# A change to a kernel

A Trainium2 kernel in raw Bass for eight cores. Each change is traced through the code before it is run; then its result is given, and at the end why.

## The inputs

From the reference program:

~~~python
kernel_name = 'mk_macaron_d1_jaxref_1024_dc22c5'
~~~

The reference program's inputs, by name, type and shape, before any split over the cores:

~~~text
L0_attn_x: float32 [2, 8192, 1024]
L0_attn_w_disp: float32 [1024, 256]
L0_attn_b_disp: float32 [256]
L0_attn_w_val: float32 [1024, 1024]
L0_attn_b_val: float32 [1024]
L0_attn_rel_pos_emb: float32 [32, 16]
L0_attn_w_state: float32 [16, 16]
L0_attn_b_state: float32 [16]
L0_attn_w_strain: float32 [16, 16]
L0_attn_b_strain: float32 [16]
L0_attn_w_state_i: float32 [16, 16]
L0_attn_w_state_j: float32 [16, 16]
L0_attn_w_pos: float32 [16, 16]
L0_attn_w_bond_out: float32 [16, 1]
L0_attn_b_bond_out: float32 [1]
L0_attn_w_damage: float32 [16, 16]
L0_attn_b_damage: float32 [16]
L0_attn_w_damage_out: float32 [16, 1]
L0_attn_b_damage_out: float32 [1]
L0_attn_w_cproj: float32 [1024, 1024]
L0_attn_b_cproj: float32 [1024]
L0_ffn_W1: float32 [1024, 4096]
L0_ffn_b1: float32 [4096]
L0_ffn_quantum_phases: float32 [4096]
L0_ffn_quantum_weights_real: float32 [4096]
L0_ffn_quantum_weights_imag: float32 [4096]
L0_ffn_W2: float32 [4096, 1024]
L0_ffn_b2: float32 [1024]
~~~

## The kernel

This version passes the check below. Parts that the changes do not touch are left out, as marked.

~~~python
import math
import numpy as np
import concourse.bass as bass
import concourse.mybir as mybir
from concourse.bass import AP
from concourse.bass_utils import run_bass_kernel_spmd
F32 = mybir.dt.float32
F32R = mybir.dt.float32r
AF = mybir.ActivationFunctionType
AL = mybir.AluOpType
AX = mybir.AxisListType
B, T, C = 2, 8192, 1024
NH, BD, HS, DELTA = 16, 16, 64, 32
DFF = 4096
NCORE = 8
TC = 2048
NCHUNK, CH = 4, 512
NJT, JT = 4, 128
HB, HALO = 64, 62
XS = HB + CH
QS = XS // 2
TCOL = HALO + CH
KC = C // 128
NU = 32
SLOT = 7 * 512
SROW = NH * 128
EPS = 1e-5
NEG = -1.0e30
TWOPI, PI, HPI = 2.0 * math.pi, math.pi, math.pi / 2.0
_CACHE = {}
class Marks:
    def __init__(self, nc, table, known):
        self.nc, self.table, self.known, self.sems, self.now = nc, table, known, {}, {}
    def sem(self, name):
        if name not in self.sems:
            self.sems[name] = self.nc.alloc_semaphore("s_" + name)
        return self.sems[name]
    def up(self, name, point=0, by=1):
        self.now[name] = self.now.get(name, 0) + by
        self.table[name, point] = self.now[name]
        return self.sem(name), by
    def dma(self, name, point=0):
        return self.up(name, point, 16)
    def at(self, name, point=0):
        return self.sem(name), self.table[name, point] if self.known else 1
    def last(self, name):
        return self.sem(name), self.now[name]
UNITS = ([("f1", 0, r) for r in range(4)] + [("f1", 1, r) for r in range(4)]
# ... lines 49 to 52 left out
B11, T3, B21, B22, T1, T2, T4 = range(7)
B12 = T3
def program(nc, M):
    up, dma, at = M.up, M.dma, M.at
    din = {}
    def DI(name, shape):
        din[name] = nc.dram_tensor(name, list(shape), F32, kind="ExternalInput")
        return din[name]
    xT = DI("xT", (C, 128 + TC))
# ... lines 62 to 66 left out
    for nm in ("bd_state", "bd_strain", "bd_damage", "bd_si", "bd_sj"):
        DI(nm, (128, 128))
    DI("master_bond", (128, 35))
    DI("master_dmg", (128, 35))
    DI("perm", (128, 256))
    DI("relpeT", (BD, DELTA))
    DI("wpos", (BD, 128))
    for nm in ("theta_t", "wreal_t", "wimag_t", "b1_t"):
        DI(nm, (128, 32))
    DI("b2_t", (128, 8))
    DI("bdisp_t", (128, 2))
    DI("bval_t", (128, 8))
    DI("bcproj_t", (128, 8))
    for nm in ("bstate_rep", "bstrain_rep", "bdmg_rep", "bdmgout_rep", "bbond_rep"):
        DI(nm, (128, 1))
    DI("iden", (128, 128))
    DI("invc", (NCHUNK, 128, TCOL - 31))
    DI("qmask", (128, HALO))
    DI("expmask", (128, 124))
    out_d = nc.dram_tensor("out", [C, TC], F32, kind="ExternalOutput")
    scratch = nc.dram_tensor("scratch", [NJT * 128 * SROW], F32, kind="Internal")
    sb = {}
    def SA(name, cols, parts=128):
        sb[name] = nc.alloc_sbuf_tensor(name, [parts, cols], F32)
        return sb[name].ap()
    x_b = SA("x_b", KC * XS)
# ... lines 93 to 95 left out
    mast_b = SA("mast_b", 35)
    mast_d = SA("mast_d", 35)
    perm_s = SA("perm_s", 256)
    iden_s = SA("iden_s", 128)
    bd_s = SA("bd_s", 5 * 128)
    ones_r = nc.alloc_sbuf_tensor("ones_r", [128, 128], F32R).ap()
    ones_f = SA("ones_f", 128)
    kq = SA("kq", 32)
    th = SA("th", 32)
    b1h = SA("b1h", 32)
    b2h = SA("b2h", 8)
    bdisps = SA("bdisps", 2)
    bvalc = SA("bvalc", 8)
    bcpcol = SA("bcpcol", 8)
    bstater = SA("bstater", 1)
    bstrainr = SA("bstrainr", 1)
    bdmgr = SA("bdmgr", 1)
    bdmgor = SA("bdmgor", 1)
    bbondr = SA("bbondr", 1)
    e_rep = SA("e_rep", 32)
    qmask_s = SA("qmask_s", HALO)
    expmask_s = SA("expmask_s", 124)
    tr_th, tr_wi, tr_s, tr_c, tr_m = (SA("tr%d" % i, 32) for i in range(5))
    wpos_s = SA("wpos_s", 128, parts=16)
    relpe_s = SA("relpe_s", 32, parts=16)
    lnt = SA("lnt", 3 * QS)
    sums = SA("sums", 64)
    ARENA = 32256
# ... lines 124 to 128 left out
    O_Q, O_LNB, O_H, O_SIN = 0, 4 * 4 * QS, 8064, 10368
    O_MEAN, O_RSTD = 13824, 13824 + XS
    O_S1, O_S5, O_U2, O_U3 = (14976 + i * QS for i in range(4))
    O_ACTS = (16128, 24192)
    O_PRE_B, O_PRE_D, O_ACT_B, O_ACT_D = 0, 2048, 4096, 6144
    O_DISP, O_SQ, O_INVC = 0, 2 * TCOL, 4 * TCOL
    O_WTM, O_WSH = (0, 2048), (4096, 6144)
    O_VAL, O_VALS, O_XN, O_SIG = 8192, 12288, 16384, 16384
    O_ATT, O_QB, O_PB, O_RB = 20992, 25088, 26236, 27384
    O_ST, O_EX, O_BV, O_WBL = 28532, (19456, 19968), 29680, (30704, 31216)
    O_EST = (28532, 18432, 29044, 18944)
    def ar(off, n):
        return arena[:, off:off + n]
    def ar_r(off, n):
        return arena_r[:, off:off + n]
    def grid(name, width, off, *dims):
        return AP(sb[name], off, [[width, 128]] + [list(d) for d in dims])
    def agrid(off, *dims):
        return grid("arena", ARENA, off, *dims)
    def agrid_r(off, *dims):
        return grid("arena_r", ARENA, off, *dims)
    ps = [nc.alloc_psum_tensor("ps%d" % i, [128, 512], F32).ap() for i in range(8)]
    def half_of(key):
        return QS if key[0] in ("a", "ln1", "ln2") and key[1] == 0 else CH // 2
    def x_off(key, kk):
        return kk * XS + (0 if half_of(key) == QS else HB)
    def x_of(key, kk):
        o = x_off(key, kk)
        return x_b[:, o:o + 2 * half_of(key)]
    def x_main(kk):
        return x_b[:, kk * XS + HB:(kk + 1) * XS]
    def xn_of(key, kk):
        o = O_XN + x_off(key, kk)
        return ar(o, 2 * half_of(key))
    def xn_main(kk):
        return ar(O_XN + kk * XS + HB, CH)
    def lnb(kk, which, n):
        return ar_r(O_LNB + kk * 2 * XS + which * XS, n)
    def slot_of(p, g):
        return (g + (NU if p[0] == "a" else 0)) % 3
    def set_of(p, g):
        if p[0] == "a":
            return 4 * ((g + 1) % 2)
        return 4 * (((g + 1) if g >= 28 and p[1] < NCHUNK - 1 else g) % 2)
    def before(p, g):
        return (p, g - 1) if g > 0 else (("b", p[1] - 1), NU - 1) if p[0] == "a" and p[1] else None
    def hidden(p, g):
        f, b, r = UNITS[g]
        return O_H + (r % 2) * 2 * XS
    def rhs(p, g, typ, kt):
        nh = half_of(p)
        f, b, r = UNITS[g]
        base = O_Q if f == "f1" else O_ACTS[b % 2]
        return ar(base + typ * 4 * QS + kt * nh, nh)
    def f1_index(b, r):
        return UNITS.index(("f1", b, r))
    def sh3(off, at0, n, shift=0):
        return agrid(off + at0 + shift, (TCOL, 2), (1, n))
    def halves(off):
        return agrid(off, (CH, 2), (1, CH))
    def val(j, lo, n):
        return ar(O_VAL + j * C + lo, n)
    def vals(j, lo, n):
        return ar(O_VALS + j * C + lo, n)
    def wblock(off, n):
        return wr[:, off:off + n]
    BD_STATE, BD_STRAIN, BD_DAMAGE, BD_SI, BD_SJ = (
        bd_s[:, i * 128:(i + 1) * 128] for i in range(5))
    QPR = ((BD_STATE, O_QB), (BD_STRAIN, O_PB), (BD_DAMAGE, O_RB))
    W_DISP = 3584
    W_VAL = [5632 + 512 * i for i in range(10)] + [512 * i for i in range(6)]
    W_CP = [2048, 3584, 4608, 5632, 6656, 7680, 8704, 9728]
    CONSTS = [
        (tr_th, "theta_t"), (kq, "wreal_t"), (tr_wi, "wimag_t"), (b1h, "b1_t"), (b2h, "b2_t"),
        (wpos_s, "wpos"), (relpe_s, "relpeT"), (bstrainr, "bstrain_rep"),
        (iden_s, "iden"), (perm_s, "perm"), (mast_b, "master_bond"), (mast_d, "master_dmg"),
        (BD_STATE, "bd_state"), (BD_STRAIN, "bd_strain"), (BD_DAMAGE, "bd_damage"),
        (BD_SI, "bd_si"), (BD_SJ, "bd_sj"),
        (bdisps, "bdisp_t"), (bvalc, "bval_t"), (bcpcol, "bcproj_t"), (bstater, "bstate_rep"),
        (bdmgr, "bdmg_rep"), (bdmgor, "bdmgout_rep"), (bbondr, "bbond_rep"),
        (qmask_s, "qmask"), (expmask_s, "expmask"),
    ]
    ORDER = (0, 2, 1, 3)
    VT = [(n, j) for n in range(2) for j in range(NJT)]
    VBANK = (0, 1, 3, 1, 3, 0, 2, 0)
    def val_steps(d):
        d0, first = (0, 16) if d < 16 else (16, 40)
        lo = min(24, -(-24 * (d - d0) // 15))
        hi = min(24, -(-24 * (d - d0 + 1) // 15))
        return [((first + k) // 8, (first + k) % 8) for k in range(lo, hi)]
    VAL_END = [max([d for d in range(DELTA) if (t, KC - 1) in val_steps(d)], default=-1)
               for t in range(8)]
    def cast_on_act(key, kk):
        return (key[0] == "ln1" and key[1] > 0) or (key[0] == "ln2" and kk < 6)
    def tensor_program(pe):
        def stats(key, kks, base):
            nh = half_of(key)
            for kk in kks:
                pe.wait_ge(*at("cast_a" if cast_on_act(key, kk) else "cast_d", (key, kk)))
                for half in range(2):
                    pe.matmul(ps[base + half][:, 0:nh], ones_r,
                              lnb(kk, 0, 2 * nh)[:, half * nh:(half + 1) * nh],
                              start=(kk == 0), stop=(kk == KC - 1))
                pe.wait_ge(*at("square", (key, kk)))
                for half in range(2):
                    mm = pe.matmul(ps[base + 2 + half][:, 0:nh], ones_r,
                                   lnb(kk, 1, 2 * nh)[:, half * nh:(half + 1) * nh],
                                   start=(kk == 0), stop=(kk == KC - 1))
                mm.then_inc(*up("sums", (key, kk)))
        def unit(p, g):
# ... lines 239 to 241 left out
            def product(a, typ, bank, opens, signal):
                for kt in range(4):
                    mm = pe.matmul(ps[bank][:, 0:nh], wr[:, w0 + a * 512 + kt * 128:
                                                         w0 + a * 512 + (kt + 1) * 128],
                                   rhs(p, g, typ, kt), start=(opens and kt == 0),
                                   stop=(kt == 3), skip_group_check=not opens)
                mm.then_inc(*up(signal, (p, g)))
            def activations(typ):
                if first:
                    ln = ("ln1" if p[0] == "a" else "ln3", p[1])
                    pe.wait_ge(*at("xn", (ln, typ)))
            pe.wait_ge(*at("w%d" % slot_of(p, g), (p, g)))
            if f == "f2":
                pe.wait_ge(*at("act_t", (p, f1_index(b, 3))))
            if p[0] == "a" and p[1] == 0 and g < 2:
                if g == 1:
                    pe.wait_ge(*at("stat_read", (("ln1", 0), 1)))
# ... lines 259 to 262 left out
            elif p[0] == "b" and g == 1:
                pe.wait_ge(*at("stat_read", (("ln3", p[1]), 1)))
            elif set_of(p, g) != set_of(p, g - 2):
# ... lines 266 to 268 left out
                else:
                    pe.wait_ge(*at("stat_read", (("ln1", p[1] + 1), 1)))
# ... lines 271 to 309 left out
        def estimates(c, j):
            if j >= 2:
                pe.wait_ge(*at("shifted", (c, j - 2)))
            else:
                pe.wait_ge(*at("logit", (c, 3)))
            for i in range(4):
                mm = pe.matmul(ps[j % 2][:, i * 128:(i + 1) * 128],
                               ar(O_EST[i] + j * 128, 128),
                               perm_s[:, (i // 2) * 128:(i // 2 + 1) * 128], start=True, stop=True)
            mm.then_inc(*up("est_mm", (c, j)))
        def turn(c, j, q):
            pe.wait_ge(*at("rd%d%d" % (j % 2, q), (c, j)))
            if (j, q) >= (0, 2):
                jj, qq = (j, q - 2) if q >= 2 else (j - 1, q + 2)
                pe.wait_ge(*at("wbl", (c, jj, qq)))
            for i in range(4):
                tr = pe.transpose(ps[2 + q % 2][:, i * 128:(i + 1) * 128],
                                  ar(O_WSH[j % 2] + (4 * q + i) * 128, 128), iden_s)
            tr.then_inc(*up("sh_t", (c, j, q)))
        def banded(c, j, q):
# ... lines 330 to 344 left out
            mm.then_inc(*up("band_mm", (c, j, q)))
        pe.wait_ge(*at("dve_setup"))
        stats(("ln1", 0), range(KC), 0)
        pe.wait_ge(*at("consts", "all"))
        pe.matmul(ps[7][:, 0:32], wpos_s, relpe_s, start=True, stop=True).then_inc(*up("epos_mm"))
        for c in range(NCHUNK):
            p, key = ("a", c), ("ln2", c)
# ... lines 352 to 457 left out
    def vector_program(v):
        def done(op):
            op.then_inc(*up("dve_step", "s"))
            v.wait_ge(*M.last("dve_step"))
        def combine_weights(p, g):
            w0 = slot_of(p, g) * SLOT
            def blk(i):
                return wr[:, w0 + i * 512:w0 + (i + 1) * 512]
            v.wait_ge(*at("w%d" % slot_of(p, g), (p, g)))
            done(v.tensor_add(blk(S1), blk(S3), blk(A22)))
            v.tensor_sub(blk(S3), blk(A11), blk(S3))
            done(v.tensor_sub(blk(S2), blk(S1), blk(A11)))
            v.tensor_sub(blk(S4), blk(A12), blk(S2)).then_inc(*up("s_done", (p, g)))
        def statistics(key, half, base):
            nh = half_of(key)
            mean, rstd = ar(O_MEAN + half * nh, nh), ar(O_RSTD + half * nh, nh)
            ta, tb = lnt[:, half * QS:half * QS + nh], lnt[:, 2 * QS:2 * QS + nh]
            v.wait_ge(*at("sums", (key, KC - 1)))
            done(v.tensor_copy(mean, ps[base + half][:, 0:nh]))
            done(v.tensor_mul(ta, mean, mean))
            op = v.scalar_tensor_tensor(ta, ps[base + 2 + half][:, 0:nh], EPS, ta, AL.add,
                                        AL.subtract)
            op.then_inc(*up("stat_read", (key, half)))
            v.wait_ge(*at("stat_read", (key, half)))
            v.wait_ge(*at("root", (key, half)))
            done(v.reciprocal(rstd, rstd))
            done(v.tensor_mul(tb, ta, rstd))
            done(v.tensor_mul(tb, tb, rstd))
            done(v.tensor_scalar(tb, tb, -0.5, 1.5, AL.mult, AL.add))
            done(v.tensor_mul(rstd, rstd, tb))
        def normalise(key, typ):
            nh, half, k0 = half_of(key), typ % 2, 4 * (typ // 2)
            q = agrid(O_Q + typ * 4 * QS, (nh, 4), (1, nh))
            src = q if key[0] == "ln1" else grid(
                "x_b", KC * XS, x_off(key, k0) + half * nh, (XS, 4), (1, nh))
            mean = agrid(O_MEAN + half * nh, (0, 4), (1, nh))
            rstd = agrid(O_RSTD + half * nh, (0, 4), (1, nh))
            done(v.tensor_sub(q, src, mean))
            v.tensor_mul(q, q, rstd).then_inc(*up("xn", (key, typ if typ != B12 else "b12")))
            v.wait_ge(*M.last("xn"))
        def combine_xn(key, typ):
            nh = half_of(key)
            def blk(t):
                return ar(O_Q + t * 4 * QS, 4 * nh)
            if typ == T1:
                op = v.tensor_sub(blk(T1), blk(B12), blk(B11))
            elif typ == T2:
                op = v.tensor_sub(blk(T2), blk(B22), blk(T1))
            elif typ == T3:
                op = v.tensor_sub(blk(T3), blk(B22), blk(B12))
            else:
                op = v.tensor_sub(blk(T4), blk(B21), blk(T2))
            op.then_inc(*up("xn", (key, typ)))
            v.wait_ge(*M.last("xn"))
        def ln_piece(key, i, base):
            if i == 0:
                statistics(key, 0, base)
                normalise(key, B11)
                statistics(key, 1, base)
            elif i == 1:
                normalise(key, B12)
                combine_xn(key, T1)
            elif i == 2:
                normalise(key, B22)
                combine_xn(key, T2)
                combine_xn(key, T3)
            else:
                normalise(key, B21)
                combine_xn(key, T4)
        def cast(key, kk):
            n = 2 * half_of(key)
            v.tensor_copy(lnb(kk, 0, n), x_of(key, kk)).then_inc(*up("cast_d", (key, kk)))
        def hidden_tail(p, g):
            f, b, r = UNITS[g]
            n, h = 2 * half_of(p), hidden(p, g)
            for i in range(2):
                m = 8 * b + r + 4 * i
                v.wait_ge(*at("sin", (p, g, i)))
                hv = ar(h + i * XS, n)
                v.scalar_tensor_tensor(hv, ar(O_SIN + i * XS, n), kq[:, m:m + 1], hv, AL.mult,
                                       AL.add).then_inc(*up("z", (p, g, i)))
        def combine_acts(p, g):
            f, b, r = UNITS[g]
            nh = half_of(p)
            def tile(t):
                return ar(O_ACTS[b % 2] + t * 4 * QS + r * nh, nh)
            v.wait_ge(*at("relu", (p, g, 1)))
            done(v.tensor_sub(tile(T1), tile(B12), tile(B11)))
            v.tensor_sub(tile(T3), tile(B22), tile(B12))
            done(v.tensor_sub(tile(T2), tile(B22), tile(T1)))
            v.tensor_sub(tile(T4), tile(B21), tile(T2)).then_inc(*up("act_t", (p, g)))
        def unit(p, g):
# ... lines 550 to 572 left out
            if f == "f1":
# ... lines 574 to 577 left out
                v.wait_ge(*at("p4", (p, g)))
                v.tensor_add(ar(h + XS, nh), u2, ps[s + 3][:, 0:nh]).then_inc(
                    *up("dve_out", (p, g)))
                return
            oa, ob = 2 * r, 2 * r + 1
            xa, xb = x_of(p, oa), x_of(p, ob)
            x11, x12, x21, x22 = xa[:, 0:nh], xa[:, nh:2 * nh], xb[:, 0:nh], xb[:, nh:2 * nh]
            def accumulate(x, src, o, last=True):
                if b == 0 and last:
                    return v.scalar_tensor_tensor(x, src, b2h[:, o:o + 1], x, AL.add, AL.add)
                return v.tensor_add(x, src, x)
            if b == 0 and p[0] == "a":
                for o in (oa, ob):
                    v.wait_ge(*at("xb%d" % o, p[1]))
            x1221 = grid("x_b", KC * XS, x_off(p, oa) + nh, (XS - nh, 2), (1, nh))
            op = v.tensor_add(x1221, agrid(O_U2, (0, 2), (1, nh)), x1221)
# ... lines 594 to 602 left out
        done(v.memset(ones_f, 1.0 / C))
        v.tensor_copy(ones_r, ones_f).then_inc(*up("dve_setup"))
        key = ("ln1", 0)
        for kk in range(KC):
            v.wait_ge(*at("xq%d" % (kk // 4), 0))
            v.tensor_copy(agrid_r(O_LNB + kk * 2 * XS, (QS, 2), (1, QS)),
                          agrid(O_Q + (kk // 4) * 8 * QS + (kk % 4) * QS, (4 * QS, 2), (1, QS))
                          ).then_inc(*up("cast_d", (key, kk)))
        v.wait_ge(*at("consts", "all"))
# ... lines 612 to 616 left out
        for c in range(NCHUNK):
# ... lines 618 to 624 left out
            for half in range(2):
                statistics(key, half, 4)
            for kk in range(KC):
                done(v.tensor_sub(xn_of(key, kk), x_of(key, kk), ar(O_MEAN, 2 * nh)))
                v.tensor_mul(xn_of(key, kk), xn_of(key, kk), ar(O_RSTD, 2 * nh)).then_inc(
                    *up("xn2", (c, kk)))
            v.wait_ge(*at("sums", (key, KC - 1)))
            if c == 0:
                for mi in range(2):
                    v.wait_ge(*at("disp_mm", ("h", mi)))
                    v.tensor_scalar_add(ar(O_DISP + mi * TCOL, HALO), ps[2 + mi][:, 0:HALO],
                                        bdisps[:, mi:mi + 1]).then_inc(
                        *up("disp_done", ("h", mi)))
            for mi in range(2):
# ... lines 639 to 744 left out
            def attended(j):
                for half in range(2):
                    v.wait_ge(*at("band_mm", (c, j, 2 * half + 1)))
                    v.tensor_add(
                        agrid(O_ATT + half * 4 * CH + j * 128, (CH, 4), (1, 128)),
                        ps[4 + (j % 2) * 2 + half].rearrange("p (k t) -> p k t", k=4),
                        bvalc[:, half * 4:(half + 1) * 4][:, :, None].broadcast_to([128, 4, 128])
                    ).then_inc(*up("att", (c, j, half)))
# ... lines 753 to 774 left out
    def scalar_program(a):
        def square(key, kk, src):
            n = 2 * half_of(key)
            dst = lnb(kk, 1, n)
            if key[0] == "ln1":
                nh = n // 2
                dst = agrid_r(O_LNB + kk * 2 * XS + XS, (nh, 2), (1, nh))
            a.activation(dst, src, AF.Square).then_inc(*up("square", (key, kk)))
        def roots(key):
            nh = half_of(key)
            for half in range(2):
                a.wait_ge(*at("stat_read", (key, half)))
                a.activation(ar(O_RSTD + half * nh, nh), lnt[:, half * QS:half * QS + nh],
                             AF.Sqrt).then_inc(*up("root", (key, half)))
        def q_tile(key, kk):
            nh = half_of(key)
            return agrid(O_Q + (kk // 4) * 8 * QS + (kk % 4) * nh, (4 * QS, 2), (1, nh))
        def ln_in(key, kk):
            if key[0] == "ln1":
                nh = half_of(key)
                a.wait_ge(*at("xq%d" % (kk // 4), key[1]))
                a.copy(agrid_r(O_LNB + kk * 2 * XS, (nh, 2), (1, nh)),
                       q_tile(key, kk)).then_inc(*up("cast_a", (key, kk)))
                square(key, kk, q_tile(key, kk))
            else:
# ... lines 800 to 804 left out
        def unit(p, g):
# ... lines 806 to 822 left out
            if tail:
                ph = half_of(prev[0])
                for i in range(2):
                    m = 8 * pb + pr + 4 * i
                    a.wait_ge(*at("z", (*prev, i)))
                    a.activation(agrid(O_ACTS[pb % 2] + i * 8 * QS + pr * ph, (4 * QS, 2), (1, ph)),
                                 agrid(h + i * XS, (ph, 2), (1, ph)), AF.Relu,
                                 bias=b1h[:, m:m + 1], scale=0.5).then_inc(*up("relu", (*prev, i)))
            a.wait_ge(*at("p5", (p, g)))
            if prev is not None:
                a.wait_ge(*at("c22", prev))
            a.copy(ar(O_S5, nh), ps[s + 2][:, 0:nh]).then_inc(*up("snap5", (p, g)))
            if f == "f1":
                a.wait_ge(*at("p2", (p, g)))
                a.copy(ar(hidden(p, g), nh), ps[s][:, 0:nh]).then_inc(*up("c11", (p, g)))
        for kk in range(KC):
            a.wait_ge(*at("xq%d" % (kk // 4), 0))
            square(("ln1", 0), kk, q_tile(("ln1", 0), kk))
        roots(("ln1", 0))
        for i, (dst, src) in enumerate(((tr_s, tr_s), (tr_c, tr_c))):
            a.wait_ge(*at("trig_arg", i))
            a.activation(dst, src, AF.Sin).then_inc(*up("trig", i))
        a.wait_ge(*at("trig_done"))
        for c in range(NCHUNK):
# ... lines 847 to 866 left out
            def val_out(t):
                n, j = VT[t]
                a.wait_ge(*at("val_mm", (c, t)))
                a.copy(val(j, n * 512, 512), ps[VBANK[t]]).then_inc(*up("val_out", (c, t)))
            def bond_out(i):
                a.wait_ge(*at("logit_mm", (c, 15 if i % 2 == 0 else 31)))
                a.activation(ar(O_EST[i], CH), ps[i], AF.Identity,
                             bias=bbondr).then_inc(*up("bond_out", (c, i)))
# ... lines 875 to 926 left out
    def sync_program(sp):
        def load_unit(p, g):
            f, b, r = UNITS[g]
            if p[0] == "b" and g < 3:
                sp.wait_ge(*at("cp_mm", (p[1], (0, 2, 6)[g])))
            elif g >= 3:
                sp.wait_ge(*at("p4", (p, g - 3)))
            elif p[1] > 0:
                sp.wait_ge(*at("p4", (("b", p[1] - 1), 29 + g)))
            s = slot_of(p, g)
            sp.dma_start(wblock(s * SLOT, 2048), (w1u if f == "f1" else w2u)[4 * b + r]).then_inc(
                *dma("w%d" % s, (p, g)))
        def load_wval(c, i):
            n, kk = i // 8, i % 8
            sp.dma_start(wblock(W_VAL[i], 512),
                         wval[kk * 128:(kk + 1) * 128, n * 512:(n + 1) * 512]).then_inc(
                *dma("wv%d" % i, c))
        def load_wcp(c, mo):
            sp.dma_start(wblock(W_CP[mo], 1024), wcpre[mo]).then_inc(*dma("wcp%d" % mo, c))
        for g in range(3):
            load_unit(("a", 0), g)
        for dst, key in CONSTS:
            sp.dma_start(dst, din[key].ap()).then_inc(*dma("consts", "all"))
        for c in range(NCHUNK):
            p = ("a", c)
            for g in range(3 if c == 0 else 0, NU):
                load_unit(p, g)
            sp.wait_ge(*at("p4", (p, 29)))
            sp.dma_start(wblock(W_DISP, 2048), wdispT.ap()).then_inc(*dma("wdisp", c))
            for i in range(16):
                if i == 3:
                    sp.wait_ge(*at("p4", (p, 30)))
                elif i == 10:
                    sp.wait_ge(*at("p4", (p, 31)))
# ... lines 961 to 992 left out
            def scr_out(j):
                sp.wait_ge(*at("w_norm", (c, j)))
                sp.dma_start(AP(scratch, j * 128 * SROW, [[SROW, 128], [1, SROW]]),
                             ar(O_WTM[j % 2], SROW)).then_inc(*dma("wr%d" % j, c))
            def scr_in(j):
                sp.wait_ge(*at("wr%d" % j, c))
                for q in range(4):
                    if j >= 2:
                        sp.wait_ge(*at("sh_t", (c, j - 2, q)))
                    sp.dma_start(ar(O_WSH[j % 2] + q * 512, 512),
                                 AP(scratch, j * 128 * SROW + q * 512,
                                    [[64 * SROW, 2], [SROW - 1, 64], [1, 512]])).then_inc(
                        *dma("rd%d%d" % (j % 2, q), (c, j)))
# ... lines 1006 to 1015 left out
    def gpsimd_program(g):
        def done(op):
            op.then_inc(*up("pool_step", "s"))
            g.wait_ge(*M.last("pool_step"))
        def range_reduce(buf):
            for _ in range(7):
                done(g.tensor_scalar(tr_m, buf, PI, -TWOPI, AL.is_gt, AL.mult))
                done(g.tensor_add(buf, buf, tr_m))
                done(g.tensor_scalar(tr_m, buf, -PI, TWOPI, AL.is_lt, AL.mult))
                done(g.tensor_add(buf, buf, tr_m))
        def load_q(c):
            nh = half_of(("ln1", c))
            t0 = 128 + c * CH - (HB if c == 0 else 0)
            for typ in (B11, B12, B21, B22):
                g.dma_start(agrid(O_Q + typ * 4 * QS, (nh, 4), (1, nh)),
                            AP(xT, (typ // 2) * 512 * (128 + TC) + t0 + (typ % 2) * nh,
                               [[128 + TC, 128], [128 * (128 + TC), 4], [1, nh]])).then_inc(
                    *dma("xq%d" % (typ // 2), c))
        load_q(0)
        for kk in range(KC):
            g.dma_start(x_of(("a", 0), kk), xT[kk * 128:(kk + 1) * 128, 128 - HB:128 + CH]
                        ).then_inc(*dma("xb%d" % kk, 0))
        g.wait_ge(*at("consts", "all"))
        done(g.tensor_copy(tr_s, tr_th))
        range_reduce(tr_s)
        g.tensor_scalar_add(tr_c, tr_th, HPI).then_inc(*up("trig_arg", 0))
        g.wait_ge(*at("trig_arg", 0))
        range_reduce(tr_c)
        done(g.tensor_scalar_mul(th, b1h, 0.1))
        g.tensor_add(th, th, tr_th).then_inc(*up("trig_arg", 1))
        g.wait_ge(*at("trig_arg", 1))
        range_reduce(th)
# ... lines 1048 to 1084 left out
def build_nc():
    if "nc" not in _CACHE:
        table = {}
        for known in (False, True):
            nc = bass.Bass("TRN2", target_bir_lowering=False)
            program(nc, Marks(nc, table, known))
        _CACHE["nc"] = nc
    return _CACHE["nc"]
def kernel(**inputs):
    ii = {k: np.asarray(v) for k, v in inputs.items()}
    x = ii["L0_attn_x"]
    def blockdiag(w):
        bd = np.zeros((128, 128), np.float32)
        for h in range(8):
            bd[h * BD:(h + 1) * BD, h * BD:(h + 1) * BD] = w
        return bd
    def units(w, halves):
        u = np.empty((16, 128, 4, 4, 128), np.float32)
        for i in range(16):
            (ca, cb), (ra, rb) = halves(i)
            for q, (col, rows) in enumerate(((ca, ra), (ca, rb), (cb, rb), (cb, ra))):
                for kt in range(4):
                    u[i, :, q, kt, :] = w[rows[kt] * 128:(rows[kt] + 1) * 128,
                                          col * 128:(col + 1) * 128]
        return u.reshape(16, 128, 2048)
    def w1_halves(i):
        b, r = i // 4, i % 4
        return (8 * b + r, 8 * b + 4 + r), (range(4), range(4, 8))
    def w2_halves(i):
        b, r = i // 4, i % 4
        return (2 * r, 2 * r + 1), (range(8 * b, 8 * b + 4), range(8 * b + 4, 8 * b + 8))
    def master(wout):
        m = np.zeros((128, 35), np.float32)
        for h in range(8):
            for k in range(BD):
                m[h * 16 + k, h * 4 + 3] = wout[k, 0]
        return m
    rows = np.arange(128)
    group, head, dd = rows // 32, rows % 32 // 4, rows % 4
    perm = np.zeros((128, 256), np.float32)
    for half in range(2):
# ... lines 1126 to 1128 left out
    for kk in range(KC):
        wdispT[:, kk * 256:(kk + 1) * 256] = wd[kk * 128:(kk + 1) * 128, :]
    common = {
# ... lines 1132 to 1138 left out
        "bd_state": blockdiag(ii["L0_attn_w_state"]),
# ... lines 1140 to 1143 left out
        "master_bond": master(ii["L0_attn_w_bond_out"]),
        "master_dmg": master(ii["L0_attn_w_damage_out"]),
        "perm": perm,
        "relpeT": np.ascontiguousarray(ii["L0_attn_rel_pos_emb"].T),
        "wpos": np.tile(ii["L0_attn_w_pos"], (1, 8)),
        "theta_t": np.ascontiguousarray(ii["L0_ffn_quantum_phases"].reshape(32, 128).T),
        "wreal_t": np.ascontiguousarray(
            ii["L0_ffn_quantum_weights_real"].reshape(32, 128).T),
        "wimag_t": np.ascontiguousarray(
            ii["L0_ffn_quantum_weights_imag"].reshape(32, 128).T),
        "b1_t": np.ascontiguousarray(ii["L0_ffn_b1"].reshape(32, 128).T),
        "b2_t": np.ascontiguousarray(ii["L0_ffn_b2"].reshape(8, 128).T),
        "bdisp_t": np.ascontiguousarray(ii["L0_attn_b_disp"].reshape(2, 128).T),
        "bval_t": np.ascontiguousarray(ii["L0_attn_b_val"].reshape(8, 128).T),
        "bcproj_t": np.ascontiguousarray(ii["L0_attn_b_cproj"].reshape(8, 128).T),
        "bstate_rep": np.tile(ii["L0_attn_b_state"], 8).reshape(128, 1),
        "bstrain_rep": np.tile(ii["L0_attn_b_strain"], 8).reshape(128, 1),
        "bdmg_rep": np.tile(ii["L0_attn_b_damage"], 8).reshape(128, 1),
        "bdmgout_rep": np.broadcast_to(
            ii["L0_attn_b_damage_out"].reshape(1, 1), (128, 1)),
        "bbond_rep": np.broadcast_to(
            ii["L0_attn_b_bond_out"].reshape(1, 1), (128, 1)),
        "iden": np.eye(128, dtype=np.float32),
    }
    common = {k: np.ascontiguousarray(v, dtype=np.float32) for k, v in common.items()}
    in_maps = []
    for core in range(NCORE):
# ... lines 1171 to 1179 left out
        qm = np.ones((128, HALO), np.float32)
        em = np.zeros((128, 124), np.float32)
# ... lines 1182 to 1193 left out
        m["qmask"] = qm
        m["expmask"] = em
# ... lines 1196 to 1205 left out
~~~

## The check

Each version is built for the chip and then run in the instruction-level simulator with its race detector on. The run must end, and the outputs must be finite and agree with the reference within bounds. A version can fail by a data race, a semaphore race, a deadlock, NaN or inf, wrong values, a read of memory that it has not written, or a refusal by the build. The simulator fills memory that was never written with NaN and refuses most reads of bytes that still belong to an earlier tile.

## Change 1, to the kernel above

~~~diff
--- before.py
+++ after.py
@@ -27,6 +27,15 @@
 EPS = 1e-5
 NEG = -1.0e30
 TWOPI, PI, HPI = 2.0 * math.pi, math.pi, math.pi / 2.0
+PACK = {}
+for _name, _cols in (("theta", 32), ("wreal", 32), ("wimag", 32), ("b1", 32), ("b2", 8),
+                     ("wpos", 128), ("relpe", 32), ("bstrain", 1), ("iden", 128), ("perm", 256),
+                     ("mast_b", 35), ("mast_d", 35), ("bd_state", 128), ("bd_strain", 128),
+                     ("bd_damage", 128), ("bd_si", 128), ("bd_sj", 128), ("bdisp", 2),
+                     ("bval", 8), ("bcproj", 8), ("bstate", 1), ("bdmg", 1), ("bdmgout", 1),
+                     ("bbond", 1), ("qmask", HALO), ("expmask", 124)):
+    PACK[_name] = (sum(n for _, n in PACK.values()), _cols)
+NPACK = sum(n for _, n in PACK.values())
 _CACHE = {}
 class Marks:
     def __init__(self, nc, table, known):
@@ -64,25 +73,8 @@
     wval = DI("wval", (C, C))
     wcpre = DI("wcpre", (KC, 128, KC * 128))
     wdispT = DI("wdispT", (128, KC * 256))
-    for nm in ("bd_state", "bd_strain", "bd_damage", "bd_si", "bd_sj"):
-        DI(nm, (128, 128))
-    DI("master_bond", (128, 35))
-    DI("master_dmg", (128, 35))
-    DI("perm", (128, 256))
-    DI("relpeT", (BD, DELTA))
-    DI("wpos", (BD, 128))
-    for nm in ("theta_t", "wreal_t", "wimag_t", "b1_t"):
-        DI(nm, (128, 32))
-    DI("b2_t", (128, 8))
-    DI("bdisp_t", (128, 2))
-    DI("bval_t", (128, 8))
-    DI("bcproj_t", (128, 8))
-    for nm in ("bstate_rep", "bstrain_rep", "bdmg_rep", "bdmgout_rep", "bbond_rep"):
-        DI(nm, (128, 1))
-    DI("iden", (128, 128))
+    DI("cpack", (128, NPACK))
     DI("invc", (NCHUNK, 128, TCOL - 31))
-    DI("qmask", (128, HALO))
-    DI("expmask", (128, 124))
     out_d = nc.dram_tensor("out", [C, TC], F32, kind="ExternalOutput")
     scratch = nc.dram_tensor("scratch", [NJT * 128 * SROW], F32, kind="Internal")
     sb = {}
@@ -93,31 +85,24 @@
     wr = SA("wr", 3 * SLOT)
     vcarry = SA("vcarry", C, parts=64)
     carry = SA("carry", 3 * 2 * HALO)
-    mast_b = SA("mast_b", 35)
-    mast_d = SA("mast_d", 35)
-    perm_s = SA("perm_s", 256)
-    iden_s = SA("iden_s", 128)
-    bd_s = SA("bd_s", 5 * 128)
+    cpack_s = SA("cpack_s", NPACK)
+    def const(name, parts=128):
+        return cpack_s[0:parts, PACK[name][0]:PACK[name][0] + PACK[name][1]]
+    mast_b, mast_d, perm_s, iden_s = map(const, ("mast_b", "mast_d", "perm", "iden"))
+    BD_STATE, BD_STRAIN, BD_DAMAGE, BD_SI, BD_SJ = map(
+        const, ("bd_state", "bd_strain", "bd_damage", "bd_si", "bd_sj"))
+    tr_th, kq, tr_wi, b1h, b2h = map(const, ("theta", "wreal", "wimag", "b1", "b2"))
+    bdisps, bvalc, bcpcol = map(const, ("bdisp", "bval", "bcproj"))
+    bstater, bstrainr, bdmgr, bdmgor, bbondr = map(
+        const, ("bstate", "bstrain", "bdmg", "bdmgout", "bbond"))
+    qmask_s, expmask_s = const("qmask"), const("expmask")
+    wpos_s, relpe_s = const("wpos", 16), const("relpe", 16)
     ones_r = nc.alloc_sbuf_tensor("ones_r", [128, 128], F32R).ap()
     ones_f = SA("ones_f", 128)
-    kq = SA("kq", 32)
     th = SA("th", 32)
-    b1h = SA("b1h", 32)
-    b2h = SA("b2h", 8)
-    bdisps = SA("bdisps", 2)
-    bvalc = SA("bvalc", 8)
-    bcpcol = SA("bcpcol", 8)
-    bstater = SA("bstater", 1)
-    bstrainr = SA("bstrainr", 1)
-    bdmgr = SA("bdmgr", 1)
-    bdmgor = SA("bdmgor", 1)
-    bbondr = SA("bbondr", 1)
     e_rep = SA("e_rep", 32)
-    qmask_s = SA("qmask_s", HALO)
-    expmask_s = SA("expmask_s", 124)
-    tr_th, tr_wi, tr_s, tr_c, tr_m = (SA("tr%d" % i, 32) for i in range(5))
-    wpos_s = SA("wpos_s", 128, parts=16)
-    relpe_s = SA("relpe_s", 32, parts=16)
+    tr_s, tr_c, tr_m = (SA("tr%d" % i, 32) for i in range(3))
+    warm = SA("warm", 1)
     lnt = SA("lnt", 3 * QS)
     sums = SA("sums", 64)
     ARENA = 32256
@@ -192,22 +177,10 @@
         return ar(O_VALS + j * C + lo, n)
     def wblock(off, n):
         return wr[:, off:off + n]
-    BD_STATE, BD_STRAIN, BD_DAMAGE, BD_SI, BD_SJ = (
-        bd_s[:, i * 128:(i + 1) * 128] for i in range(5))
     QPR = ((BD_STATE, O_QB), (BD_STRAIN, O_PB), (BD_DAMAGE, O_RB))
     W_DISP = 3584
     W_VAL = [5632 + 512 * i for i in range(10)] + [512 * i for i in range(6)]
     W_CP = [2048, 3584, 4608, 5632, 6656, 7680, 8704, 9728]
-    CONSTS = [
-        (tr_th, "theta_t"), (kq, "wreal_t"), (tr_wi, "wimag_t"), (b1h, "b1_t"), (b2h, "b2_t"),
-        (wpos_s, "wpos"), (relpe_s, "relpeT"), (bstrainr, "bstrain_rep"),
-        (iden_s, "iden"), (perm_s, "perm"), (mast_b, "master_bond"), (mast_d, "master_dmg"),
-        (BD_STATE, "bd_state"), (BD_STRAIN, "bd_strain"), (BD_DAMAGE, "bd_damage"),
-        (BD_SI, "bd_si"), (BD_SJ, "bd_sj"),
-        (bdisps, "bdisp_t"), (bvalc, "bval_t"), (bcpcol, "bcproj_t"), (bstater, "bstate_rep"),
-        (bdmgr, "bdmg_rep"), (bdmgor, "bdmgout_rep"), (bbondr, "bbond_rep"),
-        (qmask_s, "qmask"), (expmask_s, "expmask"),
-    ]
     ORDER = (0, 2, 1, 3)
     VT = [(n, j) for n in range(2) for j in range(NJT)]
     VBANK = (0, 1, 3, 1, 3, 0, 2, 0)
@@ -218,8 +191,10 @@
         return [((first + k) // 8, (first + k) % 8) for k in range(lo, hi)]
     VAL_END = [max([d for d in range(DELTA) if (t, KC - 1) in val_steps(d)], default=-1)
                for t in range(8)]
+    def in_place(key):
+        return key[0] == "ln1" and key[1] > 0
     def cast_on_act(key, kk):
-        return (key[0] == "ln1" and key[1] > 0) or (key[0] == "ln2" and kk < 6)
+        return in_place(key) or (key[0] == "ln2" and kk < 6)
     def tensor_program(pe):
         def stats(key, kks, base):
             nh = half_of(key)
@@ -255,19 +230,19 @@
                 pe.wait_ge(*at("act_t", (p, f1_index(b, 3))))
             if p[0] == "a" and p[1] == 0 and g < 2:
                 if g == 1:
-                    pe.wait_ge(*at("stat_read", (("ln1", 0), 1)))
+                    pe.wait_ge(*at("var", (("ln1", 0), 1)))
             elif p[0] == "a" and g < 2:
                 pe.wait_ge(*at("dve_out", (("b", p[1] - 1), 30 + g)))
             elif p[0] == "b" and g == 0:
                 pe.wait_ge(*at("x_att", (p[1], KC - 1)))
             elif p[0] == "b" and g == 1:
-                pe.wait_ge(*at("stat_read", (("ln3", p[1]), 1)))
+                pe.wait_ge(*at("var", (("ln3", p[1]), 1)))
             elif set_of(p, g) != set_of(p, g - 2):
                 if g == 28:
                     pe.wait_ge(*at("dve_out", (p, 27)))
                     pe.wait_ge(*at("snap5", (p, 27)))
                 else:
-                    pe.wait_ge(*at("stat_read", (("ln1", p[1] + 1), 1)))
+                    pe.wait_ge(*at("var", (("ln1", p[1] + 1), 1)))
             else:
                 pe.wait_ge(*at("dve_out", (p, g - 2)))
                 if UNITS[g - 2][0] == "f1":
@@ -345,7 +320,7 @@
             mm.then_inc(*up("band_mm", (c, j, q)))
         pe.wait_ge(*at("dve_setup"))
         stats(("ln1", 0), range(KC), 0)
-        pe.wait_ge(*at("consts", "all"))
+        pe.wait_ge(*at("consts"))
         pe.matmul(ps[7][:, 0:32], wpos_s, relpe_s, start=True, stop=True).then_inc(*up("epos_mm"))
         for c in range(NCHUNK):
             p, key = ("a", c), ("ln2", c)
@@ -468,31 +443,34 @@
             v.tensor_sub(blk(S3), blk(A11), blk(S3))
             done(v.tensor_sub(blk(S2), blk(S1), blk(A11)))
             v.tensor_sub(blk(S4), blk(A12), blk(S2)).then_inc(*up("s_done", (p, g)))
-        def statistics(key, half, base):
+        def moments(key, half, base):
             nh = half_of(key)
-            mean, rstd = ar(O_MEAN + half * nh, nh), ar(O_RSTD + half * nh, nh)
-            ta, tb = lnt[:, half * QS:half * QS + nh], lnt[:, 2 * QS:2 * QS + nh]
+            mean, ta = ar(O_MEAN + half * nh, nh), lnt[:, half * QS:half * QS + nh]
             v.wait_ge(*at("sums", (key, KC - 1)))
             done(v.tensor_copy(mean, ps[base + half][:, 0:nh]))
             done(v.tensor_mul(ta, mean, mean))
-            op = v.scalar_tensor_tensor(ta, ps[base + 2 + half][:, 0:nh], EPS, ta, AL.add,
-                                        AL.subtract)
-            op.then_inc(*up("stat_read", (key, half)))
-            v.wait_ge(*at("stat_read", (key, half)))
+            v.scalar_tensor_tensor(ta, ps[base + 2 + half][:, 0:nh], EPS, ta, AL.add,
+                                   AL.subtract).then_inc(*up("var", (key, half)))
+        def root(key, half):
+            nh = half_of(key)
+            rstd, ta = ar(O_RSTD + half * nh, nh), lnt[:, half * QS:half * QS + nh]
+            tb = lnt[:, 2 * QS:2 * QS + nh]
             v.wait_ge(*at("root", (key, half)))
-            done(v.reciprocal(rstd, rstd))
-            done(v.tensor_mul(tb, ta, rstd))
-            done(v.tensor_mul(tb, tb, rstd))
-            done(v.tensor_scalar(tb, tb, -0.5, 1.5, AL.mult, AL.add))
-            done(v.tensor_mul(rstd, rstd, tb))
-        def normalise(key, typ):
-            nh, half, k0 = half_of(key), typ % 2, 4 * (typ // 2)
-            q = agrid(O_Q + typ * 4 * QS, (nh, 4), (1, nh))
-            src = q if key[0] == "ln1" else grid(
-                "x_b", KC * XS, x_off(key, k0) + half * nh, (XS, 4), (1, nh))
-            mean = agrid(O_MEAN + half * nh, (0, 4), (1, nh))
-            rstd = agrid(O_RSTD + half * nh, (0, 4), (1, nh))
+            done(v.tensor_mul(tb, rstd, rstd))
+            done(v.scalar_tensor_tensor(tb, tb, -0.5, ta, AL.mult, AL.mult))
+            done(v.scalar_tensor_tensor(rstd, tb, 1.5, rstd, AL.add, AL.mult))
+        def quarter(key, typ, row):
+            nh = half_of(key)
+            return (agrid(O_Q + typ * 4 * QS, (nh, 4), (1, nh)),
+                    agrid(row + (typ % 2) * nh, (0, 4), (1, nh)))
+        def centre(key, typ):
+            nh = half_of(key)
+            q, mean = quarter(key, typ, O_MEAN)
+            src = q if in_place(key) else grid(
+                "x_b", KC * XS, x_off(key, 4 * (typ // 2)) + (typ % 2) * nh, (XS, 4), (1, nh))
             done(v.tensor_sub(q, src, mean))
+        def scale(key, typ):
+            q, rstd = quarter(key, typ, O_RSTD)
             v.tensor_mul(q, q, rstd).then_inc(*up("xn", (key, typ if typ != B12 else "b12")))
             v.wait_ge(*M.last("xn"))
         def combine_xn(key, typ):
@@ -511,18 +489,24 @@
             v.wait_ge(*M.last("xn"))
         def ln_piece(key, i, base):
             if i == 0:
-                statistics(key, 0, base)
-                normalise(key, B11)
-                statistics(key, 1, base)
+                moments(key, 0, base)
+                centre(key, B11)
+                root(key, 0)
+                scale(key, B11)
+                moments(key, 1, base)
             elif i == 1:
-                normalise(key, B12)
+                centre(key, B12)
+                root(key, 1)
+                scale(key, B12)
                 combine_xn(key, T1)
             elif i == 2:
-                normalise(key, B22)
+                centre(key, B22)
+                scale(key, B22)
                 combine_xn(key, T2)
                 combine_xn(key, T3)
             else:
-                normalise(key, B21)
+                centre(key, B21)
+                scale(key, B21)
                 combine_xn(key, T4)
         def cast(key, kk):
             n = 2 * half_of(key)
@@ -586,7 +570,7 @@
                 if b == 0 and last:
                     return v.scalar_tensor_tensor(x, src, b2h[:, o:o + 1], x, AL.add, AL.add)
                 return v.tensor_add(x, src, x)
-            if b == 0 and p[0] == "a":
+            if b == 0 and p[0] == "a" and p[1] > 0:
                 for o in (oa, ob):
                     v.wait_ge(*at("xb%d" % o, p[1]))
             x1221 = grid("x_b", KC * XS, x_off(p, oa) + nh, (XS - nh, 2), (1, nh))
@@ -600,15 +584,14 @@
             accumulate(x12, ps[s + 2][:, 0:nh], oa)
             v.wait_ge(*at("p4", (p, g)))
             accumulate(x21, ps[s + 3][:, 0:nh], ob).then_inc(*up("dve_out", (p, g)))
+        v.memset(warm, 1.0)
         done(v.memset(ones_f, 1.0 / C))
         v.tensor_copy(ones_r, ones_f).then_inc(*up("dve_setup"))
         key = ("ln1", 0)
         for kk in range(KC):
-            v.wait_ge(*at("xq%d" % (kk // 4), 0))
-            v.tensor_copy(agrid_r(O_LNB + kk * 2 * XS, (QS, 2), (1, QS)),
-                          agrid(O_Q + (kk // 4) * 8 * QS + (kk % 4) * QS, (4 * QS, 2), (1, QS))
-                          ).then_inc(*up("cast_d", (key, kk)))
-        v.wait_ge(*at("consts", "all"))
+            v.wait_ge(*at("x0_%d" % kk))
+            cast(key, kk)
+        v.wait_ge(*at("consts"))
         v.wait_ge(*at("epos_mm"))
         v.tensor_scalar_add(e_rep, ps[7][:, 0:32], bstrainr)
         combine_weights(("a", 0), 0)
@@ -623,9 +606,12 @@
                 v.wait_ge(*at("dve_out", (p, NU - 1)))
                 cast(key, kk)
             for half in range(2):
-                statistics(key, half, 4)
+                moments(key, half, 4)
             for kk in range(KC):
                 done(v.tensor_sub(xn_of(key, kk), x_of(key, kk), ar(O_MEAN, 2 * nh)))
+                if kk == 0:
+                    for half in range(2):
+                        root(key, half)
                 v.tensor_mul(xn_of(key, kk), xn_of(key, kk), ar(O_RSTD, 2 * nh)).then_inc(
                     *up("xn2", (c, kk)))
             v.wait_ge(*at("sums", (key, KC - 1)))
@@ -776,16 +762,20 @@
         def square(key, kk, src):
             n = 2 * half_of(key)
             dst = lnb(kk, 1, n)
-            if key[0] == "ln1":
+            if in_place(key):
                 nh = n // 2
                 dst = agrid_r(O_LNB + kk * 2 * XS + XS, (nh, 2), (1, nh))
             a.activation(dst, src, AF.Square).then_inc(*up("square", (key, kk)))
         def roots(key):
             nh = half_of(key)
+            a.activation(warm, warm, AF.Ln)
             for half in range(2):
-                a.wait_ge(*at("stat_read", (key, half)))
-                a.activation(ar(O_RSTD + half * nh, nh), lnt[:, half * QS:half * QS + nh],
-                             AF.Sqrt).then_inc(*up("root", (key, half)))
+                r = ar(O_RSTD + half * nh, nh)
+                a.wait_ge(*at("var", (key, half)))
+                a.activation(r, lnt[:, half * QS:half * QS + nh], AF.Ln).then_inc(
+                    *up("ln", (key, half)))
+                a.wait_ge(*at("ln", (key, half)))
+                a.activation(r, r, AF.Exp, scale=-0.5).then_inc(*up("root", (key, half)))
         def q_tile(key, kk):
             nh = half_of(key)
             return agrid(O_Q + (kk // 4) * 8 * QS + (kk % 4) * nh, (4 * QS, 2), (1, nh))
@@ -835,9 +825,10 @@
             if f == "f1":
                 a.wait_ge(*at("p2", (p, g)))
                 a.copy(ar(hidden(p, g), nh), ps[s][:, 0:nh]).then_inc(*up("c11", (p, g)))
+        a.wait_ge(*at("dve_setup"))
         for kk in range(KC):
-            a.wait_ge(*at("xq%d" % (kk // 4), 0))
-            square(("ln1", 0), kk, q_tile(("ln1", 0), kk))
+            a.wait_ge(*at("x0_%d" % kk))
+            square(("ln1", 0), kk, x_of(("ln1", 0), kk))
         roots(("ln1", 0))
         for i, (dst, src) in enumerate(((tr_s, tr_s), (tr_c, tr_c))):
             a.wait_ge(*at("trig_arg", i))
@@ -943,10 +934,13 @@
                 *dma("wv%d" % i, c))
         def load_wcp(c, mo):
             sp.dma_start(wblock(W_CP[mo], 1024), wcpre[mo]).then_inc(*dma("wcp%d" % mo, c))
+        for kk in range(KC):
+            sp.dma_start(x_of(("a", 0), kk), xT[kk * 128:(kk + 1) * 128, 128 - HB:128 + CH]
+                         ).then_inc(*dma("x0_%d" % kk))
+            if kk == 3:
+                sp.dma_start(cpack_s, din["cpack"].ap()).then_inc(*dma("consts"))
         for g in range(3):
             load_unit(("a", 0), g)
-        for dst, key in CONSTS:
-            sp.dma_start(dst, din[key].ap()).then_inc(*dma("consts", "all"))
         for c in range(NCHUNK):
             p = ("a", c)
             for g in range(3 if c == 0 else 0, NU):
@@ -999,10 +993,11 @@
                 for q in range(4):
                     if j >= 2:
                         sp.wait_ge(*at("sh_t", (c, j - 2, q)))
-                    sp.dma_start(ar(O_WSH[j % 2] + q * 512, 512),
-                                 AP(scratch, j * 128 * SROW + q * 512,
-                                    [[64 * SROW, 2], [SROW - 1, 64], [1, 512]])).then_inc(
-                        *dma("rd%d%d" % (j % 2, q), (c, j)))
+                    for b in range(2):
+                        sp.dma_start(ar(O_WSH[j % 2] + q * 512, 512)[b * 64:(b + 1) * 64],
+                                     AP(scratch, (2 * j + b) * 64 * SROW + q * 512,
+                                        [[SROW - 1, 64], [1, 512]])).then_inc(
+                            *dma("rd%d%d" % (j % 2, q), (c, j)))
             scr_out(0)
             scr_out(1)
             scr_in(0)
@@ -1024,18 +1019,13 @@
                 done(g.tensor_scalar(tr_m, buf, -PI, TWOPI, AL.is_lt, AL.mult))
                 done(g.tensor_add(buf, buf, tr_m))
         def load_q(c):
-            nh = half_of(("ln1", c))
-            t0 = 128 + c * CH - (HB if c == 0 else 0)
+            nh, t0 = CH // 2, 128 + c * CH
             for typ in (B11, B12, B21, B22):
                 g.dma_start(agrid(O_Q + typ * 4 * QS, (nh, 4), (1, nh)),
                             AP(xT, (typ // 2) * 512 * (128 + TC) + t0 + (typ % 2) * nh,
                                [[128 + TC, 128], [128 * (128 + TC), 4], [1, nh]])).then_inc(
                     *dma("xq%d" % (typ // 2), c))
-        load_q(0)
-        for kk in range(KC):
-            g.dma_start(x_of(("a", 0), kk), xT[kk * 128:(kk + 1) * 128, 128 - HB:128 + CH]
-                        ).then_inc(*dma("xb%d" % kk, 0))
-        g.wait_ge(*at("consts", "all"))
+        g.wait_ge(*at("consts"))
         done(g.tensor_copy(tr_s, tr_th))
         range_reduce(tr_s)
         g.tensor_scalar_add(tr_c, tr_th, HPI).then_inc(*up("trig_arg", 0))
@@ -1136,35 +1126,36 @@
             ii["L0_attn_w_cproj"].reshape(KC, 128, KC, 128).transpose(2, 1, 0, 3)
             .reshape(KC, 128, KC * 128)),
         "wdispT": wdispT,
+    }
+    small = {
         "bd_state": blockdiag(ii["L0_attn_w_state"]),
         "bd_strain": blockdiag(ii["L0_attn_w_strain"]),
         "bd_damage": blockdiag(ii["L0_attn_w_damage"]),
         "bd_si": blockdiag(ii["L0_attn_w_state_i"]),
         "bd_sj": blockdiag(ii["L0_attn_w_state_j"]),
-        "master_bond": master(ii["L0_attn_w_bond_out"]),
-        "master_dmg": master(ii["L0_attn_w_damage_out"]),
+        "mast_b": master(ii["L0_attn_w_bond_out"]),
+        "mast_d": master(ii["L0_attn_w_damage_out"]),
         "perm": perm,
-        "relpeT": np.ascontiguousarray(ii["L0_attn_rel_pos_emb"].T),
+        "relpe": ii["L0_attn_rel_pos_emb"].T,
         "wpos": np.tile(ii["L0_attn_w_pos"], (1, 8)),
-        "theta_t": np.ascontiguousarray(ii["L0_ffn_quantum_phases"].reshape(32, 128).T),
-        "wreal_t": np.ascontiguousarray(
-            ii["L0_ffn_quantum_weights_real"].reshape(32, 128).T),
-        "wimag_t": np.ascontiguousarray(
-            ii["L0_ffn_quantum_weights_imag"].reshape(32, 128).T),
-        "b1_t": np.ascontiguousarray(ii["L0_ffn_b1"].reshape(32, 128).T),
-        "b2_t": np.ascontiguousarray(ii["L0_ffn_b2"].reshape(8, 128).T),
-        "bdisp_t": np.ascontiguousarray(ii["L0_attn_b_disp"].reshape(2, 128).T),
-        "bval_t": np.ascontiguousarray(ii["L0_attn_b_val"].reshape(8, 128).T),
-        "bcproj_t": np.ascontiguousarray(ii["L0_attn_b_cproj"].reshape(8, 128).T),
-        "bstate_rep": np.tile(ii["L0_attn_b_state"], 8).reshape(128, 1),
-        "bstrain_rep": np.tile(ii["L0_attn_b_strain"], 8).reshape(128, 1),
-        "bdmg_rep": np.tile(ii["L0_attn_b_damage"], 8).reshape(128, 1),
-        "bdmgout_rep": np.broadcast_to(
-            ii["L0_attn_b_damage_out"].reshape(1, 1), (128, 1)),
-        "bbond_rep": np.broadcast_to(
-            ii["L0_attn_b_bond_out"].reshape(1, 1), (128, 1)),
+        "theta": ii["L0_ffn_quantum_phases"].reshape(32, 128).T,
+        "wreal": ii["L0_ffn_quantum_weights_real"].reshape(32, 128).T,
+        "wimag": ii["L0_ffn_quantum_weights_imag"].reshape(32, 128).T,
+        "b1": ii["L0_ffn_b1"].reshape(32, 128).T,
+        "b2": ii["L0_ffn_b2"].reshape(8, 128).T,
+        "bdisp": ii["L0_attn_b_disp"].reshape(2, 128).T,
+        "bval": ii["L0_attn_b_val"].reshape(8, 128).T,
+        "bcproj": ii["L0_attn_b_cproj"].reshape(8, 128).T,
+        "bstate": np.tile(ii["L0_attn_b_state"], 8).reshape(128, 1),
+        "bstrain": np.tile(ii["L0_attn_b_strain"], 8).reshape(128, 1),
+        "bdmg": np.tile(ii["L0_attn_b_damage"], 8).reshape(128, 1),
+        "bdmgout": np.broadcast_to(ii["L0_attn_b_damage_out"].reshape(1, 1), (128, 1)),
+        "bbond": np.broadcast_to(ii["L0_attn_b_bond_out"].reshape(1, 1), (128, 1)),
         "iden": np.eye(128, dtype=np.float32),
     }
+    pack = np.zeros((128, NPACK), np.float32)
+    for name, w in small.items():
+        pack[0:w.shape[0], PACK[name][0]:PACK[name][0] + PACK[name][1]] = w
     common = {k: np.ascontiguousarray(v, dtype=np.float32) for k, v in common.items()}
     in_maps = []
     for core in range(NCORE):
@@ -1191,8 +1182,9 @@
             cnt = np.clip(tok + 1, 1, DELTA).astype(np.float32)
             cnt[tok < 0] = DELTA
             inv[0, :, :] = 1.0 / cnt[None, :]
-        m["qmask"] = qm
-        m["expmask"] = em
+        m["cpack"] = pack.copy()
+        m["cpack"][:, PACK["qmask"][0]:PACK["qmask"][0] + HALO] = qm
+        m["cpack"][:, PACK["expmask"][0]:PACK["expmask"][0] + 124] = em
         m["invc"] = np.ascontiguousarray(inv)
         in_maps.append(m)
     nc = build_nc()
~~~

### Trace

1. The hunks, in order.
 - `PACK`/`NPACK`: column offsets for one packed constant tensor.
 - 26 DRAM inputs become `cpack`; the SBUF constants become slices of `cpack_s`. `warm` [128,1] is new; `tr0`..`tr4` shrink to three.
 - `CONSTS` goes; `in_place(key)` arrives.
 - PE waits move from "stat_read" to "var"; the "consts" point loses "all".
 - `statistics`/`normalise` split into `moments`, `root`, `centre`, `scale`.
 - The chunk-0 "xb" wait goes; chunk-0 casts read `x_b` after "x0_kk".
 - `roots`: Sqrt becomes Ln then Exp, preceded by Ln on `warm`.
 - Scalar waits on "dve_setup"; its chunk-0 squares read `x_b`.
 - Sync loads `x_b` and `cpack`; `scr_in` issues two DMAs per quarter.
 - gpsimd drops `load_q(0)` and its `x_b` loads; the host builds `cpack`.

2. Do the pack offsets tile the columns? `sum(n for _, n in PACK.values())` is evaluated before the entry is stored. theta 0, wreal 32, wimag 64, b1 96, b2 128, wpos 136, relpe 264, bstrain 296, iden 297, perm 425, mast_b 681, mast_d 716, the five bd blocks from 751, bdisp 1391, bval 1393, bcproj 1401, four single columns from 1409, qmask 1413, expmask 1475, end 1599. The host writes `pack[0:w.shape[0], ...]`; wpos and relpe have 16 rows, matching `const("wpos", 16)`. Every name is filled by `small` or, for qmask and expmask, per core. The zeros below row 16 are never selected by those two slices. SBUF columns barely change.

3. Do constant readers wait for the load? One DMA increments "consts" by 16. PE, vector and gpsimd each run `wait_ge(*at("consts"))`, and the key `("consts", 0)` is entered by `dma("consts")`. Scalar reads constants such as `b1h` after "trig_done" or after vector's "z". The producer of "trig_done" is among the left-out lines.

4. Chunk-0 x: `x_of(("a",0),kk)` begins at kk*576 and spans 576 columns. Sync signals a separate "x0_kk" per block. kk=0 covers columns 0..575, kk=4 2304..2879, kk=7 4032..4607. Vector waits on each before `cast`, and scalar on each before `square`. Both read with width 576 and write contiguous `lnb(kk,0)` and `lnb(kk,1)`, whose last ends at 4608+8*1152=13824, which is `O_MEAN`. No overlap there.

5. With `load_q(0)` gone, who writes `O_Q` for chunk 0? `centre` does. `in_place(("ln1",0))` is false, so the source is `x_b`. B11=0 takes blocks 0..3, half 0; B12=1 the same blocks, half 1; B21=2 and B22=3 take blocks 4..7, halves 0 and 1. That matches the quarters the DMA used to bring. For ln1 with chunk>0 `q` stays in place, and ln3 reads `x_b`.

6. Could removing the chunk-0 "xb" wait let vector add into unloaded `x_b`? Vector itself waited on all eight "x0_kk" earlier in its program. Scalar's reads of the old values end in "square", which PE waits on before "sums", and `moments` waits on "sums" before any unit result exists. The update cannot precede the squares.

7. LayerNorm order. `moments` finishes `mean` and its square through `done`, then signals "var" on the last op. Scalar waits on "var", writes ln into rstd, signals "ln", waits on it, then runs Exp with scale -0.5 and signals "root". `root` waits on that before reading rstd or `ta`. The refinement is tb=r², tb=(-0.5·r²)·var, r=(tb+1.5)·r, the usual Newton step for 1/sqrt(var). In the ln2 loop both roots run before the first product. In `ln_piece`, half 0 is scaled before `moments(key,1)`, and half 1's root comes before `scale(B12)`; B22 reuses half 1, B21 half 0. For ln1 and ln3, PE reuse of the banks waits on "var", signalled by the last PSUM read. The arithmetic and order hold.

8. `scr_in`: for j=2, b=1 the source is (5)*64*SROW + q*512, equal to the old second leading block, 2*128*SROW+64*SROW. Both DMAs add 16 to one semaphore; `M.dma` runs twice, so the table keeps the second total, e.g. 32 on first use. The Trainium skill says only the full count means landed, and the wait is for both together. For j>=2, "sh_t" of j-2 precedes the reissue, and `turn` had waited on the earlier full count. No early pass arises.

9. Is the first read of `warm` ordered? `v.memset(warm, 1.0)` has no increment, but it precedes the `ones_f` memset and the copy that signals "dve_setup". Scalar waits on "dve_setup". The skill's PSUM page states that the VectorE queue is strict FIFO, so the later op's completion covers the memset. First use is initialised.

10. What does `warm` hold at later uses? The only printed write besides `a.activation(warm, warm, AF.Ln)` is the single memset of 1.0 before the chunk loop. `roots` runs that instruction at every call, input and output being the same bytes.
 - Call 1, `roots(("ln1", 0))`: ln(1.0)=0, so `warm` is 0.
 - Call 2, for ("ln2",0): ln(0) = -inf, stored in `warm`.
 - Call 3, for ("ln3",0): ln(-inf) is NaN, and it remains NaN.
 The later call sites are in left-out lines, but vector waits on `at("root", (key, half))` for ln2 in each chunk, and the only printed increment of "root" is inside `roots`. `warm` is declared in this change, and no printed hunk resets it. The skill says special inputs yield per-function constants; nothing turns zero into a finite logarithm here.

11. Does that value reach an output? No printed line reads `warm` except the same instruction, so rstd stays finite: var includes EPS 1e-5, hence even zero columns give a finite logarithm. The infinity is therefore an intermediate one, written by an instruction at the second LayerNorm of chunk 0. The check's category counts NaN or inf on the way, so a finite-value check on results stops there.

12. Forecast: the packing, split DMAs and reordered statistics close. The certain fault on any schedule is the in-place Ln of `warm`, 1 → 0 → -inf. The remaining uncertainty is whether a non-finite scratch value that feeds no output is flagged; non-finite appearing on the way is the first expected failure.

Verdict before the run: it produces NaN or inf (chance of passing: 23 in 100).

### Result

The version produced NaN or inf.

~~~text
NonfiniteError: dt.float32@warm_set:[[1, 128], [1, 1]]_acted has 128 nan elements, 100%
~~~

## Trying a fix

Step 10 found this fault. `warm_set` in the message is `warm`; 128 is its partition count, one column each, all NaN, as step 10 derives for the third in-place Ln. The repair must keep the Ln input at 1.0, so the result gets a column of its own.

~~~diff
--- before.py
+++ after.py
@@ -103,5 +103,5 @@
     e_rep = SA("e_rep", 32)
     tr_s, tr_c, tr_m = (SA("tr%d" % i, 32) for i in range(3))
-    warm = SA("warm", 1)
+    warm = SA("warm", 2)
     lnt = SA("lnt", 3 * QS)
     sums = SA("sums", 64)
@@ -769,5 +769,5 @@
         def roots(key):
             nh = half_of(key)
-            a.activation(warm, warm, AF.Ln)
+            a.activation(warm[:, 1:2], warm[:, 0:1], AF.Ln)
             for half in range(2):
                 r = ar(O_RSTD + half * nh, nh)
~~~

The memset fills both columns before "dve_setup", and column 0 is never written again, so every call computes ln(1.0) = 0. SBUF grows by one fp32 column. Repeated writes of column 1 are separated by the waits on "ln" inside `roots`, whose producer follows on the same engine. The main risk is a later fault in the left-out lines that the early NaN stop hid. Chance of passing: 85 in 100.

The patched version passed the check.

The run confirms that a separate output column is enough: the patched version passed, so no second fault stood behind the NaN. It does not show what calls 1 to 3 held; the patched version was not run on a chip. The patch cures the fault for the check. It adds no wait and keeps the whole change, the Ln on `warm` before each pair of roots included, at the cost of one more column.

## Why change 1 failed

The deciding rule comes from the check: a NaN that an activation writes ends the run, even where no result depends on it. That applies to a dummy activation too, and one that overwrites its own input must stay finite under repetition.

Before the change there was no `warm`, and `roots` ran Sqrt from `lnt` into the rstd row, so no call took its input from the call before.

No printed line other than this instruction reads `warm`, so by the code a chip's outputs would not be affected; that was not run.

On a chip. Only the checker objects to this; by the code and the pages no harm to the result on a chip follows (not run).

The trace in hindsight. Step 10 decided it, and the passing run bears it out.

Step 11 is doubtful where it says a finite-value check "stops there", at the infinity of the second LayerNorm: the message counts NaN, which step 10's arithmetic places at the third call. The message does not give the call, so this stays open.

Step 10's call order ("ln2" then "ln3") rested on left-out lines. Its "nothing turns zero into a finite logarithm" was assumed, and the NaN does not settle it, since a finite negative value left by call 2 would also give NaN at call 3.

The result settles step 12's doubt: here a NaN in scratch that feeds no output is flagged. The offsets in step 2, the 13824 of step 4 and the 32 of step 8 hold.

To carry over. When a change adds a dummy activation to warm a table, iterate it over every call: if output and input are the same bytes, check that the function stays finite under repetition, even when no other instruction reads the result.
